# A change to a kernel

A Trainium2 kernel in raw Bass. Each change is traced through the code before it is run; then its result is given, and at the end why.

## The inputs

From the reference program:

~~~python
kernel_name = 'mk_seq_postln_d1_jaxref_r4_c0add1'
_drawn_inputs = setup_inputs
def setup_inputs(seed: int=0):
    np.random.seed(seed)
    _w = jnp.asarray
    def _L0_attn_setup():
        import jax, jax.numpy as jnp
        import numpy as np
        HIDDEN = 256
        STATE = 16
        BATCH = 4
        SEQ = 1024
        LN_EPS = 1e-05
        key = jax.random.key(seed)
        k_x, k_a, k_b, k_c, k_d = jax.random.split(key, 5)
        x = jax.random.normal(k_x, (BATCH, SEQ, HIDDEN), dtype=jnp.float32)
        A = jax.random.normal(k_a, (STATE, STATE), dtype=jnp.float32) * 0.1
        B = jax.random.normal(k_b, (STATE, HIDDEN), dtype=jnp.float32) * 0.1
        C = jax.random.normal(k_c, (HIDDEN, STATE), dtype=jnp.float32) * 0.1
        D = jax.random.normal(k_d, (HIDDEN, HIDDEN), dtype=jnp.float32) * 0.1
        gamma = jnp.ones((HIDDEN,), dtype=jnp.float32)
        beta = jnp.zeros((HIDDEN,), dtype=jnp.float32)
        return {'x': x, 'A': A, 'B': B, 'C': C, 'D': D, 'gamma': gamma, 'beta': beta}
    _L0_attn_in = _L0_attn_setup()
    def _L0_ffn_setup():
        import jax, jax.numpy as jnp
        import numpy as np
        BLOCK = 16
        _GRID = jnp.array([0.0, 0.5, 1.0, 1.5, 2.0, 3.0, 4.0, 6.0], dtype=jnp.float32)
        _MID = jnp.array([0.25, 0.75, 1.25, 1.75, 2.5, 3.5, 5.0], dtype=jnp.float32)
        def fp4_quant_dequant(x):
            shape = x.shape
            xb = x.reshape(shape[:-1] + (shape[-1] // BLOCK, BLOCK))
            scale = jnp.max(jnp.abs(xb), axis=-1, keepdims=True) / 6.0
            scale = jnp.maximum(scale, jnp.float32(1e-12))
            xn = xb / scale
            idx = jnp.searchsorted(_MID, jnp.abs(xn))
            q = _GRID[idx] * jnp.sign(xn) * scale
            return q.reshape(shape)
        def fp4_linear(x, w):
            xq = fp4_quant_dequant(x)
            wq = fp4_quant_dequant(w)
            return jnp.einsum('bsk,nk->bsn', xq, wq)
        key = jax.random.key(seed)
        k1, k2, k3, k4 = jax.random.split(key, 4)
        H, I = (256, 704)
        x = jax.random.normal(k1, (4, 1024, H), dtype=jnp.float32)
        w_gate = jax.random.normal(k2, (I, H), dtype=jnp.float32) * 0.02
        w_up = jax.random.normal(k3, (I, H), dtype=jnp.float32) * 0.02
        w_down = jax.random.normal(k4, (H, I), dtype=jnp.float32) * 0.02
        return {'x': x, 'w_gate': w_gate, 'w_up': w_up, 'w_down': w_down}
    _L0_ffn_in = _L0_ffn_setup()
    _d = {'L0_attn_x': _L0_attn_in['x'], 'L0_attn_A': _L0_attn_in['A'], 'L0_attn_B': _L0_attn_in['B'], 'L0_attn_C': _L0_attn_in['C'], 'L0_attn_D': _L0_attn_in['D'], 'L0_attn_gamma': _L0_attn_in['gamma'], 'L0_attn_beta': _L0_attn_in['beta'], 'L0_ffn_w_gate': _L0_ffn_in['w_gate'], 'L0_ffn_w_up': _L0_ffn_in['w_up'], 'L0_ffn_w_down': _L0_ffn_in['w_down']}
    _x0 = _d['L0_attn_x']
    _d['L0_attn_x'] = jax.random.normal(jax.random.fold_in(jax.random.key(seed), 1), (4, 2048, 256), dtype=_x0.dtype)
    del _x0
    return _d
def setup_inputs(seed=0):
    import zlib
    import numpy as np
    out = dict(_drawn_inputs(seed))
    spreads = {'L0_attn_gamma': (1.0, 0.2), 'L0_attn_beta': (0.0, 0.1)}
    factors = {}
    for name, (base, spread) in spreads.items():
        noise = np.random.default_rng([zlib.crc32(name.encode()), seed]).standard_normal(out[name].shape)
        drawn = base * np.exp(spread * noise) if base else spread * noise
        out[name] = jnp.asarray(drawn.astype(out[name].dtype))
    for name, factor in factors.items():
        out[name] = (out[name] * factor).astype(out[name].dtype)
    return out
~~~

## The kernel

This version passes the check below. Parts that the changes do not touch are left out, as marked.

~~~python
from contextlib import ExitStack
import concourse.bass as bass
from concourse import mybir
F32 = mybir.dt.float32
F32R = mybir.dt.float32r
ALU = mybir.AluOpType
ACT = mybir.ActivationFunctionType
AX_X = mybir.AxisListType.X
P = 128
CHUNK = 8
SUPER = 8
BLOCK = 16
# ... lines 13 to 18 left out
def ssm_fp4_ffn(nc, x, A, B, C, D, gamma, beta, w_gate, w_up, w_down, out):
# ... lines 20 to 42 left out
    NKD = len(KD)
# ... lines 44 to 49 left out
    W_GROUPS = [(0, "gu", 0, 2), (1, "gu", 2, 2), (1, "gu", 4, 2), (2, "gu", 6, 2), (2, "gu", 8, 1),
                (3, "gu", 9, 2), (4, "dA", 0, 0), (4, "dB", 0, 0), (5, "dA", 1, 0), (5, "dB", 1, 0)]
# ... lines 52 to 58 left out
    with ExitStack() as ctx:
        def sb(name, shape, dt=F32):
            return ctx.enter_context(nc.sbuf_tensor(name, shape, dt))
        def bank(name):
            return ctx.enter_context(nc.psum_tensor(name, [P, 512], F32))
        def sem(name):
            return ctx.enter_context(nc.semaphore(name))
        ident = sb("ident", [P, P])
        neg_half = sb("neg_half", [P, 1])
        eps = sb("eps", [P, 1])
        unread = sb("unread", [P, 1])
# ... lines 70 to 92 left out
        carry = sb("carry", [N, BATCH, SPB + 1])
        enter = sb("enter", [P, SUPERS])
        FREE = 2 * W_COLS
        scratch = sb("scratch", [P, FREE + 17 * H])
        wX = scratch[:, 0:W_COLS]
        wM = scratch[:, W_COLS:2 * W_COLS]
        wAm = sb("wAm", [P, 3, W_COLS // BLOCK])
        wTwice = sb("wTwice", [P, KH, P])
        def view(at, width, copies):
            assert at + width <= FREE + 17 * H
            part = scratch[:, at:at + width]
            return part if copies == 1 else part.rearrange("p (b k) -> p b k", b=copies)
        DOWN = WG_ROWS * H
        x1 = view(0, CHUNK * H, CHUNK)
        hAm = view(CHUNK * H, 4 * FB, 4)
        hSc = view(CHUNK * H + 4 * FB, 4 * FB, 4)
        hRc = view(CHUNK * H + 8 * FB, 4 * FB, 4)
        outTile = view(DOWN, RING * H, RING)
        hTail = view(DOWN + RING * H, 2 * P, 2)
        silu = view(W_COLS, 2 * FF, 2)
        hx = view(W_COLS + 2 * FF, 2 * FF, 2)
        hq = view(W_COLS + DOWN, 2 * FF, 2)
        xTile = view(FREE, RING * H, RING)
        xb = view(FREE + 4 * H, RING * H, RING)
        x1p = view(FREE + 8 * H, RING * H, RING)
        xq = view(FREE + 12 * H, 2 * H, 2)
        xm = view(FREE + 14 * H, 2 * H, 2)
        junk = view(FREE + 16 * H, H, 1)
        assert CHUNK * H + 12 * FB <= DOWN and 4 * FF <= DOWN
        xtHi = sb("xtHi", [P, 2, KH, P], F32R)
        xtLo = sb("xtLo", [P, 2, KH, P], F32R)
        htHi = sb("htHi", [P, 2, NKD, P], F32R)
        htLo = sb("htLo", [P, 2, NKD, P], F32R)
        xtTile = sb("xtTile", [P, RING, KH, P])
        stTile = sb("stTile", [P, RING, P], F32R)
        tHi = sb("tHi", [P, 2, KH, P], F32R)
        tLo = sb("tLo", [P, 2, KH, P], F32R)
        qPad = htHi[:, :, 0:SUPER // 2, :].bitcast(F32)
        cHi = xtHi[0:N, 0, :, :].rearrange("p c k -> p (c k)")
        cLo = xtLo[0:N, 0, :, :].rearrange("p c k -> p (c k)")
        nr2t = sb("nr2t", [P, CHUNK]); nr3t = sb("nr3t", [P, CHUNK])
        ms1 = sb("ms1", [P, CHUNK]); ve1t = sb("ve1t", [P, CHUNK]); rs1 = sb("rs1", [P, CHUNK])
        sum2 = sb("sum2", [P, CHUNK]); nm2t = sb("nm2t", [P, CHUNK]); ss2 = sb("ss2", [P, CHUNK])
        ve2t = sb("ve2t", [P, CHUNK]); rs2 = sb("rs2", [P, CHUNK])
        sum3 = sb("sum3", [P, CHUNK]); nm3t = sb("nm3t", [P, CHUNK]); ss3 = sb("ss3", [P, CHUNK])
        ve3t = sb("ve3t", [P, CHUNK]); rs3 = sb("rs3", [P, CHUNK])
        xAm = sb("xAm", [P, 4, HB]); xSc = sb("xSc", [P, 4, HB]); xRc = sb("xRc", [P, 4, HB])
        gu = ctx.enter_context(nc.psum_tensor("gu", [P, 3 * 512], F32))
        yb = bank("yb")
        turned = ctx.enter_context(nc.psum_tensor("turned", [P, 2 * 512], F32))
        grid = ctx.enter_context(nc.psum_tensor("grid", [P, 2 * 512], F32))
        GU_CUTS = [(0, 512), (512, 1024), (1024, GU)]
        amH = gu[:, GU:GU + FB]
        xt = turned[:, 0:H]
        ht = turned[:, H:H + NKD * P]
        db = turned[:, 512:512 + H]
        hm = grid[:, 0:FF]
        pwBank = gu[:, 0:512]
        gBank = [gu[:, 512:1024], grid[:, 0:512]]
        xtBank = [[yb[:, 0:512], gu[:, 1024:1536]], [grid[:, 0:512], gu[:, 1024:1536]]]
        dBank = turned[:, 512:1024]
        cBank = turned[:, 0:512]
        wbanks = [turned[:, 0:512], grid[:, 512:1024]]
        fBank = [gu[:, 512:1024], turned[:, 512:1024]]
        chainBank = [gu[:, 0:512], grid[:, 0:512]]
# ... lines 158 to 164 stand in the diff
        s_sums = sem("s_sums"); s_sumc = sem("s_sumc"); s_local = sem("s_local"); s_tDiag = sem("s_tDiag"); s_tMat = sem("s_tMat"); s_dc = sem("s_dc"); s_last = sem("s_last"); s_wzero = sem("s_wzero"); s_wtwice = sem("s_wtwice")
        s_link = [sem("s_link0"), sem("s_link1")]; s_linkc = [sem("s_linkc0"), sem("s_linkc1")]
        s_st_ps = sem("s_st_ps"); s_sthi = sem("s_sthi"); s_states = sem("s_states")
        s_wmax = sem("s_wmax"); s_wsum = sem("s_wsum"); s_wam = sem("s_wam"); s_wxn = sem("s_wxn"); s_wm = sem("s_wm"); s_wg = sem("s_wg")
        s_wq = sem("s_wq"); s_wt = sem("s_wt"); s_whi = sem("s_whi"); s_wlo = sem("s_wlo")
        s_ld = [sem(f"s_ld{r}") for r in range(RING)]
        s_ldt = [sem(f"s_ldt{r}") for r in range(RING)]
        s_ldx = [sem(f"s_ldx{r}") for r in range(RING)]
        s_st = [sem(f"s_st{r}") for r in range(RING)]
        s_thi = sem("s_thi"); s_tlo = sem("s_tlo")
        s_y = sem("s_y"); s_sq1 = sem("s_sq1"); s_ve1 = sem("s_ve1"); s_pow1 = sem("s_pow1")
        s_nr2 = sem("s_nr2"); s_nr3 = sem("s_nr3")
        s_u = sem("s_u"); s_xb = sem("s_xb"); s_x1p = sem("s_x1p")
        s_nm2 = sem("s_nm2"); s_sq2 = sem("s_sq2"); s_ve2 = sem("s_ve2"); s_pow2 = sem("s_pow2")
        s_x1 = sem("s_x1"); s_amx = sem("s_amx"); s_xnx = sem("s_xnx"); s_mx = sem("s_mx")
        s_gx = sem("s_gx"); s_qx = sem("s_qx"); s_tx = sem("s_tx"); s_xhi = sem("s_xhi"); s_xlo = sem("s_xlo")
        s_gate = sem("s_gate"); s_up = sem("s_up"); s_silu = sem("s_silu"); s_h = sem("s_h")
        s_hi = sem("s_hi"); s_lo = sem("s_lo"); s_t = sem("s_t")
        s_amh = sem("s_amh"); s_xnh = sem("s_xnh"); s_mh = sem("s_mh"); s_gh = sem("s_gh"); s_qh = sem("s_qh")
        s_dn = sem("s_dn")
        s_r = sem("s_r"); s_nm3 = sem("s_nm3"); s_sq3 = sem("s_sq3"); s_ve3 = sem("s_ve3")
        s_pow3 = sem("s_pow3"); s_out = sem("s_out")
        s_xam = sem("s_xam"); s_xsc = sem("s_xsc"); s_xsum = sem("s_xsum")
        s_ham = sem("s_ham"); s_hsc = sem("s_hsc"); s_hsum = sem("s_hsum")
        s_dve = sem("s_dve")
        dve_own = [0]
        x_v = x.rearrange("b (h p t) d -> (b h) p t d", p=P, t=CHUNK)
        out_v = out.rearrange("b (h p t) d -> (b h) p t d", p=P, t=CHUNK)
        def blocks(ap):
            return ap.rearrange("p (b k) -> p b k", k=BLOCK)
        def each_block(ap, n):
            return ap.unsqueeze(2).to_broadcast([P, n, BLOCK])
        PEELED = 2
        def copied(eng, u):
            eng.wait_ge(s_xtc, sum(k not in VECTOR_COPIES for k in range(u + 1)))
            if min(VECTOR_COPIES) <= u:
                eng.wait_ge(s_xtcv, sum(k in VECTOR_COPIES for k in range(u + 1)))
        def run(eng, ops, first):
            last = max(lag for _, lag in ops)
            def step(h, i, inside):
                for op, lag in ops:
                    if inside or 0 <= CHUNK * h + i - lag < TILES:
                        op(h, i - lag)
            for h in range(PEELED):
                for i in range(CHUNK):
                    if CHUNK * h + i >= first:
                        step(h, i, False)
            with eng.Fori(PEELED, HALVES) as h:
                for i in range(CHUNK):
                    step(h, i, True)
            for i in range(last):
                step(HALVES, i, False)
        def done(h, m):
            return h * CHUNK + (m + 1)
        def done_dma(h, m):
            return h * (16 * CHUNK // RING) + 16 * (m // RING + 1)
        def w_target(g, low):
            _, what, k, n = W_GROUPS[g]
            src = wbanks[g % 2]
            if what == "gu":
                dst = (wguLo if low else wguHi)[:, :, k * P:(k + n) * P].rearrange("p c (r k) -> p r c k", k=P)
                return dst, src[:, 0:n * KH * P].rearrange("p (r c k) -> p r c k", r=n, c=KH)
            first = 0 if what == "dA" else KDA
            return ((wdLo if low else wdHi)[:, first:first + KDA, k * P:(k + 1) * P],
                    src[:, 0:KDA * P].rearrange("p (c k) -> p c k", k=P))
# ... lines 230 to 243 left out
        def down_bank(h, m):
            return yb[:, 0:H] if is_late(h, m) else db
# ... lines 246 to 254 left out
        def as_f32(ap):
            return ap.bitcast(F32)
# ... lines 257 to 264 left out
        def _(sp):
# ... lines 266 to 297 left out
            sp.wait_ge(s_pad, 1)
            for q, part_ in enumerate((cHi, cLo, cHi)):
                sp.dma_start(as_f32(cStack[N * q:N * q + N, :]), as_f32(part_)).then_inc(s_cstack, 16)
            load_x(4)
            load_x(5)
            sp.wait_ge(s_qpad0, 1)
            for c in range(SUPER):
                r = SUPER - 1 - c
                sp.dma_start(qPad[N * r:N * r + N, c // 4, c % 4, :],
                             qRev[:, 0:CHUNK, :].rearrange("p a n -> p (a n)")).then_inc(s_qpad, 16)
# ... lines 308 to 319 left out
            def load_states(h, m):
# ... lines 321 to 328 left out
                for q, part_ in enumerate((statesHi, statesHi, statesLo)):
                    if isinstance(tile, int) and tile == 0 and q % 2 == 0:
                        sp.wait_ge(s_states if q else s_sthi, 1)
                    sp.dma_start(as_f32(stTile[N * q:N * q + N, r, :]), as_f32(part_[rows, cols])).then_inc(s_ld[r], 16)
# ... lines 333 to 356 left out
        def _(pool):
            nc.gpsimd.memset(neg_half[:, :], -0.5).then_inc(s_half, 1)
            nc.gpsimd.memset(ident[:, :], 0.0).then_inc(s_const, 1)
# ... lines 360 to 363 left out
            pool.wait_ge(s_const, 1)
            nc.gpsimd.affine_select(out=ident[:, :], in_=ident[:, :], compare_op=ALU.not_equal, fill=1.0,
                                    base=0, pattern=[[-1, P]], channel_multiplier=1).then_inc(s_const, 1)
            pool.wait_ge(s_const, 2)
            nc.gpsimd.tensor_copy(tMat[:, :], ident[:, :]).then_inc(s_tDiag, 1)
            nc.gpsimd.memset(qPad, 0.0).then_inc(s_qpad0, 1)
            nc.gpsimd.memset(as_f32(cStack[:, :]), 0.0)
            nc.gpsimd.memset(as_f32(stTile[:, :, :]), 0.0).then_inc(s_pad, 1)
# ... lines 372 to 389 left out
            def w_twice():
                pool.wait_ge(s_wlo, len(W_GROUPS))
                nc.gpsimd.tensor_copy(wdHi[REST:P, NKD - 1, :], as_f32(wdLo[REST:P, NKD - 1, :])).then_inc(s_wzero, 1)
                nc.gpsimd.tensor_copy(wdLo[0:REST, NKD - 1, :], as_f32(wdHi[0:REST, NKD - 1, :])).then_inc(s_wzero, 1)
                pool.wait_ge(s_wzero, 2)
                nc.gpsimd.memset(as_f32(wdLo[REST:P, NKD - 1, :]), 0.0).then_inc(s_wzero, 1)
# ... lines 396 to 410 left out
            def t_lo(h, m):
                pool.wait_ge(s_thi, done(h, m))
                nc.gpsimd.tensor_tensor(tLo[:, m % 2, :, :], tile_columns(h, m), as_f32(tHi[:, m % 2, :, :]),
# ... lines 414 to 511 left out
        def _(act):
# ... lines 513 to 531 left out
            act.wait_ge(s_half, 1)
            nc.scalar.activation(unread[:, :], neg_half[:, :], ACT.Silu)
            act.wait_ge(s_const, 2)
            def pw_init():
                act.wait_ge(s_small, 32)
                nc.scalar.copy(power[:, 0, :], aRaw[:, :]).then_inc(s_pwc, 1)
                nc.scalar.copy(qRev[:, CHUNK, :], ident[0:N, 0:N]).then_inc(s_pwc, 1)
                nc.scalar.copy(sRev[:, SUPER, :], ident[0:N, 0:N]).then_inc(s_pwc, 1)
# ... lines 540 to 550 left out
            def sums_copy(p):
                act.wait_ge(s_sums, BPP * (p + 1))
                nc.scalar.copy(as_f32(statesHi[:, p * 512:(p + 1) * 512]), fBank[p][:, :]).then_inc(s_sumc, 1)
# ... lines 554 to 559 left out
            def mean_square(h, m):
                j = m % CHUNK
                act.wait_ge(s_y, done(h, m))
                nc.scalar.activation(yb[:, H:2 * H], yb[:, 0:H], ACT.Square, scale=1.0 / 16.0,
# ... lines 564 to 598 left out
            def silu_gate(h, m):
                act.wait_ge(s_gate, done(h, m))
                nc.scalar.activation(silu[:, m % 2, :], gu[:, 0:FF], ACT.Silu).then_inc(s_silu, 1)
# ... lines 602 to 720 left out
            nr2(0, 0)
            norm2(0, 0)
            sums_copy(1)
            w_hi(8)
            nm2(0, 1)
            sq2(0, 1)
            last_states(1)
            x_abs(0, 0)
            ve2(0, 1)
            mean_square(0, 2)
            w_hi(9)
            ve1(0, 2)
            nr2(0, 1)
            t_hi(0, 4)
            norm2(0, 1)
            x_hi(0, 0)
            nm2(0, 2)
            sq2(0, 2)
            ve2(0, 2)
            mean_square(0, 3)
            x_abs(0, 1)
            t_hi(0, 5)
            ve1(0, 3)
            nr2(0, 2)
            norm2(0, 2)
            silu_gate(0, 0)
            nm2(0, 3)
            x_hi(0, 1)
            sq2(0, 3)
            x_abs(0, 2)
            ve2(0, 3)
            mean_square(0, 4)
            t_hi(0, 6)
            ve1(0, 4)
            nr2(0, 3)
            norm2(0, 3)
            silu_gate(0, 1)
            nm2(0, 4)
            x_hi(0, 2)
            sq2(0, 4)
            x_abs(0, 3)
            ve2(0, 4)
            nr2(0, 4)
            norm2(0, 4)
            h_abs(0, 0)
            mean_square(0, 5)
            t_hi(0, 7)
            ve1(0, 5)
            states_hi(1)
            h_abs(0, 1)
            silu_gate(0, 2)
            nm2(0, 5)
            x_abs(0, 4)
            h_hi(0, 0)
            mean_square(0, 6)
            sq2(0, 5)
            ve1(0, 6)
            ve2(0, 5)
            x_hi(0, 3)
            run(act, [(norm3, 11), (nm3, 9), (sq3, 9), (nr2, 3), (norm2, 3), (t_hi, 0), (h_hi, 7), (h_abs, 6),
                      (silu_gate, 5), (nm2, 2), (x_hi, 4), (sq2, 2), (nr3, 10), (ve2, 2), (mean_square, 1),
                      (x_abs, 3), (ve1, 1), (ve3, 9)], FILLED["act"])
        @block.vector
        def _(dve):
            def own(ins):
# ... lines 786 to 791 stand in the diff
                own(nc.vector.tensor_reduce(csum[:, 0:KH], dBank.rearrange("p (c k) -> p c k", c=KH), AX_X, ALU.add))
                own(nc.vector.tensor_scalar(csum[:, KH:2 * KH], csum[:, 0:KH], -1.0 / H, None, ALU.mult))
                for c in range(KH):
                    bias = csum[:, KH + c:KH + c + 1]
                    own(nc.vector.tensor_scalar(dHi[:, c, :], dBank[:, c * H:(c + 1) * H], bias, None, ALU.add))
                    ins = nc.vector.scalar_tensor_tensor(out=dLo[:, c, :], in0=dBank[:, c * H:(c + 1) * H], scalar=bias,
                                                         in1=as_f32(dHi[:, c, :]), op0=ALU.add, op1=ALU.subtract)
                ins.then_inc(s_dDone, 1)
                dve.wait_ge(s_dT, 2)
                own(nc.vector.tensor_reduce(csum[0:N, 0:1], cBank[0:N, 0:H], AX_X, ALU.add))
                own(nc.vector.tensor_scalar(csum[0:N, 1:2], csum[0:N, 0:1], -1.0 / H, None, ALU.mult))
                own(nc.vector.tensor_scalar(cHi, cBank[0:N, 0:H], csum[0:N, 1:2], None, ALU.add))
                nc.vector.scalar_tensor_tensor(out=cLo, in0=cBank[0:N, 0:H], scalar=csum[0:N, 1:2], in1=as_f32(cHi),
                                               op0=ALU.add, op1=ALU.subtract).then_inc(s_dDone, 1)
            def xt_copy(u):
                dve.wait_ge(s_xt, u + 1)
                nc.vector.tensor_copy(x_columns(u), xtBank[u // 16][u % 2]).then_inc(s_xtcv, 1)
            def w_max(k):
                at, n = W_PIECES[k]
                b0, nb = at // BLOCK, n // BLOCK
                for q, (first, count) in enumerate(((0, 1), (1, 3), (2, 1), (4, 1))):
                    if k == first:
                        dve.wait_ge(s_wload[q], 16 * count)
                nc.vector.tensor_reduce(wAm[:, 0, b0:b0 + nb], blocks(wX[:, at:at + n]), AX_X, ALU.max,
                                        apply_absolute_value=True).then_inc(s_wmax, 1)
            def w_recip(k):
                at, n = W_PIECES[k]
                b0, nb = at // BLOCK, n // BLOCK
                am, sc, up_ = (wAm[:, q, b0:b0 + nb] for q in range(3))
                dve.wait_ge(s_wmax, k + 1)
                nc.vector.tensor_scalar(sc, am, SIXTH, MIN_SCALE, ALU.mult, ALU.max)
                own(nc.vector.tensor_scalar(up_, am, SIXTH_UP, MIN_SCALE, ALU.mult, ALU.max))
                nc.vector.reciprocal(am, up_).then_inc(s_wam, 1)
            def w_sum(k):
                at, n = W_PIECES[k]
                wx, wm = wX[:, at:at + n], wM[:, at:at + n]
                dve.wait_ge(s_wm, k + 1)
                nc.vector.scalar_tensor_tensor(out=wx, in0=wm, scalar=LEAST, in1=wx, op0=ALU.max,
                                               op1=ALU.add).then_inc(s_wsum, 1)
            def w_grid(k):
                at, n = W_PIECES[k]
                wx, wm = wX[:, at:at + n], wM[:, at:at + n]
                dve.wait_ge(s_wsum, k + 1)
                nc.vector.scalar_tensor_tensor(out=wm, in0=wm, scalar=LEAST, in1=wx, op0=ALU.max,
                                               op1=ALU.subtract, reverse1=True).then_inc(s_wg, 1)
            def w_lo(g):
                dve.wait_ge(s_whi, g + 1)
                hi, _ = w_target(g, 0)
                dst, src = w_target(g, 1)
                nc.vector.tensor_tensor(dst, src, as_f32(hi), ALU.subtract).then_inc(s_wlo, 1)
            def link(p, k):
                bank_ = chainBank[p]
                ent = enter[:, p * SPP:(p + 1) * SPP]
                mine = carry[:, p * BPP:(p + 1) * BPP, :]
                dve.wait_ge(s_link[p], k + 1)
                if k == 0:
                    ins = nc.vector.tensor_copy(ent, bank_[:, 0:SPP])
                elif k == 1:
                    dve.wait_ge(s_last, p + 1)
                    ins = nc.vector.tensor_tensor(mine[:, :, 1:], by_batch(bank_[0:N, 0:SPP]),
                                                  last_chunks(p, SUPER - 1), ALU.add)
                elif k < ROUNDS + 2:
                    d = 2 ** (k - 2)
                    ins = nc.vector.tensor_tensor(mine[:, :, 1 + d:], mine[:, :, 1 + d:],
                                                  by_batch(bank_[0:N, 0:SPP])[:, :, 0:SPB - d], ALU.add)
# ... lines 857 to 859 left out
            def states_lo(p):
                dve.wait_ge(s_sthi, p + 1)
                cols = slice(p * 512, (p + 1) * 512)
                nc.vector.tensor_tensor(statesLo[:, cols], fBank[p][:, :], as_f32(statesHi[:, cols]),
                                        ALU.subtract).then_inc(s_states, 1)
            def scale_gamma(h, m):
# ... lines 866 to 869 left out
                nc.vector.scalar_tensor_tensor(out=yb[:, 0:H], in0=yb[:, 0:H], scalar=rs1[:, j:j + 1],
                                               in1=gamma_b[:, :], op0=ALU.mult, op1=ALU.mult).then_inc(s_u, 1)
            def add_x(h, m):
# ... lines 873 to 875 left out
                nc.vector.scalar_tensor_tensor(out=x1p[:, r, :], in0=yb[:, 0:H], scalar=1.0, in1=xb[:, r, :],
# ... lines 877 to 899 left out
            def x_lo(h, m):
                dve.wait_ge(s_xhi, done(h, m))
                nc.vector.tensor_tensor(xtLo[:, m % 2, :, :].rearrange("p c k -> p (c k)"), xt,
                                        as_f32(xtHi[:, m % 2, :, :]).rearrange("p c k -> p (c k)"),
                                        ALU.subtract).then_inc(s_xlo, 1)
            def times_up(h, m):
                dve.wait_ge(s_silu, done(h, m))
                dve.wait_ge(s_up, done(h, m))
                nc.vector.tensor_tensor(hx[:, m % 2, :], silu[:, m % 2, :], gu[:, FF:GU], ALU.mult).then_inc(s_h, 1)
# ... lines 909 to 942 left out
            def h_lo(h, m):
                if not is_last(h, m):
                    dve.wait_ge(s_hi, done(h, m))
                if is_last(h, m):
                    for k in range(2):
                        dve.wait_ge(s_hi, part(h, m, k))
                        part_ = slice(KDA * k, KDA * (k + 1))
                        nc.vector.tensor_tensor(htLo[:, m % 2, part_, :].rearrange("p c k -> p (c k)"), last_ht[k],
                                                as_f32(htHi[:, m % 2, part_, :]).rearrange("p c k -> p (c k)"),
                                                ALU.subtract).then_inc(s_lo, 1)
                    return
                nc.vector.tensor_tensor(htLo[:, m % 2, :, :].rearrange("p c k -> p (c k)"), ht,
                                        as_f32(htHi[:, m % 2, :, :]).rearrange("p c k -> p (c k)"),
# ... lines 956 to 1021 left out
            x_recip(0, 0)
            w_lo(8)
            x_sum(0, 0)
            x_grid(0, 0)
            w_lo(9)
            link(1, 0)
            scale_gamma(0, 2)
            x_max(0, 1)
            add_x(0, 2)
            x_scale(0, 1)
            x_lo(0, 0)
            x_recip(0, 1)
            link(1, 1)
            x_sum(0, 1)
            x_grid(0, 1)
            link(1, 2)
            scale_gamma(0, 3)
            x_max(0, 2)
            add_x(0, 3)
            x_scale(0, 2)
            x_recip(0, 2)
            x_lo(0, 1)
            times_up(0, 0)
            link(1, 3)
            x_sum(0, 2)
            h_max(0, 0)
            x_grid(0, 2)
            h_scale(0, 0)
            link(1, 4)
            h_recip(0, 0)
            x_max(0, 3)
            scale_gamma(0, 4)
            x_scale(0, 3)
            add_x(0, 4)
            link(1, 5)
            x_recip(0, 3)
            x_lo(0, 2)
            times_up(0, 1)
            link(1, 6)
            h_max(0, 1)
            x_sum(0, 3)
            h_scale(0, 1)
            link(1, 7)
            x_grid(0, 3)
            h_recip(0, 1)
            x_max(0, 4)
            h_sum(0, 0)
            x_scale(0, 4)
            h_grid(0, 0)
            x_recip(0, 4)
            states_lo(1)
            scale_gamma(0, 5)
            h_sum(0, 1)
            add_x(0, 5)
            h_grid(0, 1)
            times_up(0, 2)
            h_lo(0, 0)
            x_sum(0, 4)
            h_max(0, 2)
            x_lo(0, 3)
            h_scale(0, 2)
            h_recip(0, 2)
            add_x1(0, 0)
            run(dve, [(x_grid, 2), (scale_gamma, 0), (x_max, 1), (add_x, 0), (x_scale, 1), (h_lo, 5), (x_recip, 1),
                      (h_sum, 4), (times_up, 3), (h_grid, 4), (x_lo, 2), (h_max, 3), (add_x1, 5), (h_scale, 3),
# ... lines 1087 to 1096 stand in the diff
                    for k in range(KH):
                        ins = nc.tensor.transpose(dBank[:, c * H + k * P:c * H + (k + 1) * P],
                                                  dRaw[:, k, c * P:(c + 1) * P], ident[:, :])
                ins.then_inc(s_dT, 1)
                for k in range(KH):
                    ins = nc.tensor.transpose(cBank[0:N, k * P:(k + 1) * P], cRaw[:, k, :], ident[:, :])
                ins.then_inc(s_dT, 1)
            def pw(e):
                return power[:, 2 * e, :]
            def pwT(e):
                return power[:, 2 * e + 1, :]
            def powers(e):
                pe.wait_ge(s_pwc, POWER_COPIES[e])
                if e == 0:
                    nc.tensor.transpose(pwBank[0:N, 0:N], aRaw[:, :], ident[0:N, 0:N]).then_inc(s_pw, 1)
                    return
                nc.tensor.matmul(pwBank[0:N, 0:N], pwT(e - 1), pw(e - 1), start=True, stop=True)
                ins = nc.tensor.matmul(pwBank[0:N, N:2 * N], pw(e - 1), pwT(e - 1), start=True, stop=True)
                if e <= LOG_C + LOG_S:
                    rev, e0 = (qRev, e) if e <= LOG_C else (sRev, e - LOG_C)
                    n_new = 2 ** (e0 - 1)
                    ins = nc.tensor.matmul(pwBank[0:N, 2 * N:(2 + n_new) * N], pw(e - 1),
                                           rev[:, CHUNK - n_new:CHUNK, :].rearrange("p a n -> p (a n)"),
                                           start=True, stop=True)
                ins.then_inc(s_pw, 1)
            def g_products():
                pe.wait_ge(s_pwc, POWER_COPIES[LOG_C + 1])
                for c in range(KH):
                    nc.tensor.matmul(gBank[c][:, 0:2 * N], bRaw[:, c * P:(c + 1) * P],
                                     qRev[:, CHUNK - 1:CHUNK + 1, :].rearrange("p a n -> p (a n)"),
                                     start=True, stop=True).then_inc(s_g, 1)
            def x_transposes(u):
                h, t = u // 4, 2 * (u % 4)
                if u % 4 == 0:
                    pe.wait_ge(s_xload[h], 16)
                if u == 16:
                    pe.wait_ge(s_gc, KH)
                if u >= 2:
                    copied(pe, u - 2)
                to = xtBank[u // 16][u % 2]
                for q in range(2 * KH):
                    ins = nc.tensor.transpose(to[:, q * P:(q + 1) * P], xT[:, h, t + q // KH, q % KH, :], ident[:, :])
                ins.then_inc(s_xt, 1)
            def w_transposes(g):
                piece, what, k, n = W_GROUPS[g]
                pe.wait_ge(s_wq, piece + 1)
                if g == 0:
                    pe.wait_ge(s_dDone, 2)
                if g >= 2:
                    pe.wait_ge(s_wlo, g - 1)
                to = wbanks[g % 2]
                if what == "gu":
                    for q in range(n * KH):
                        at = k * H + q * P
                        ins = nc.tensor.transpose(to[:, q * P:(q + 1) * P], wM[:, at:at + P], ident[:, :])
                else:
                    for q, row in enumerate(KD[:KDA] if what == "dA" else KD[KDA:]):
                        at = WG_ROWS * H + k * FF + row
                        if row + P <= FF:
                            ins = nc.tensor.transpose(to[:, q * P:(q + 1) * P], wM[:, at:at + P], ident[:, :])
                            continue
                        pe.wait_ge(s_wtwice, k + 1)
                        ins = nc.tensor.transpose(to[:, q * P:(q + 1) * P], wTwice[:, k, :], ident[:, :])
                ins.then_inc(s_wt, 1)
            def pair_sums(b):
# ... lines 1162 to 1176 left out
            def chunk_states(p):
                pe.wait_ge(s_sumc, p + 1)
                pe.wait_ge(s_tMat, 16 * (CHUNK // 2 - 1))
                nc.tensor.matmul(fBank[p][:, :], tMat[:, :], as_f32(statesHi[:, p * 512:(p + 1) * 512]),
# ... lines 1181 to 1183 left out
            def link(p, k):
                to = chainBank[p]
                mine = carry[:, p * BPP:(p + 1) * BPP, :]
                if k == 0:
# ... lines 1188 to 1190 left out
                    for c in range(SUPER - 1):
                        ins = nc.tensor.matmul(to[:, 0:SPP], flat(sRev[:, 2 + c:2 + c + SUPER, :]), last_chunks(p, c),
# ... lines 1193 to 1196 left out
                if k == 1:
                    nc.tensor.matmul(to[0:N, 0:SPP], pwT(LOG_C), enter[0:N, p * SPP:(p + 1) * SPP],
                                     start=True, stop=True).then_inc(s_link[p], 1)
                elif k < ROUNDS + 2:
                    pe.wait_ge(s_pwc, POWER_COPIES[LOG_C + LOG_S + k - 1])
                    nc.tensor.matmul(to[0:N, 0:SPP], pwT(LOG_C + LOG_S + k - 2), mine[:, :, 1:],
                                     start=True, stop=True).then_inc(s_link[p], 1)
                elif k == ROUNDS + 2:
                    nc.tensor.matmul(to[:, 0:SPP], flat(sRev[:, 1:1 + SUPER, :]), mine[:, :, 0:SPB],
                                     start=True, stop=True).then_inc(s_link[p], 1)
                else:
                    pe.wait_ge(s_qpad, 16 * SUPER)
                    cols = fBank[p][:, :].rearrange("p (s c) -> p s c", c=SUPER)
                    for c in range(SUPER):
                        ins = nc.tensor.matmul(cols[:, :, c], qPad[:, c // 4, c % 4, :], enter[:, p * SPP:(p + 1) * SPP],
                                               start=False, stop=True, skip_group_check=True)
                    ins.then_inc(s_st_ps, 1)
            def split_products(to, terms, first=True, last=True):
                passes = [(l, r) for (lh, ll), (rh, rl) in terms for l, r in ((lh, rh), (lh, rl), (ll, rh))]
                for q, (l, r) in enumerate(passes):
                    ins = nc.tensor.matmul(to, l, r, start=(first and q == 0), stop=(last and q == len(passes) - 1))
                return ins
            def layer(h, m):
                r = m % RING
                tile = h * CHUNK + m
                if isinstance(tile, int) and tile == 0:
                    copied(pe, 15)
                    pe.wait_ge(s_cstack, 48)
                pe.wait_ge(s_tlo, done(h, m))
                pe.wait_ge(s_ld[r], 3 * done_dma(h, m))
                if not isinstance(tile, int) or tile >= 1:
                    pe.wait_ge(s_x1p, done(h, m - 1))
                nc.tensor.matmul(yb[:, 0:H], stTile[:, r, :], cStack[:, :], start=True, stop=False)
                split_products(yb[:, 0:H], [((tHi[:, m % 2, c, :], tLo[:, m % 2, c, :]), (dHi[:, c, :], dLo[:, c, :]))
                                            for c in range(KH)], first=False).then_inc(s_y, 1)
            def x_turn(h, m):
                tile = h * CHUNK + m
                pe.wait_ge(s_qx, done(h, m))
                if not isinstance(tile, int) or tile >= 3:
                    pe.wait_ge(s_lo, done(h, m - 3))
                elif tile == 0:
                    pe.wait_ge(s_wlo, len(W_GROUPS))
                for c in range(KH):
                    ins = nc.tensor.transpose(xt[:, c * P:(c + 1) * P], xm[:, m % 2, c * P:(c + 1) * P], ident[:, :])
                ins.then_inc(s_tx, 1)
            def ffn_up(k):
                first, last = GU_CUTS[k]
                def op(h, m):
                    tile = h * CHUNK + m
                    if k == 0:
                        pe.wait_ge(s_xlo, done(h, m))
                    if not isinstance(tile, int) or tile >= 1:
                        pe.wait_ge([s_silu, s_h, s_hsc][k], done(h, m - 1))
                    elif k == 0:
                        pe.wait_ge(s_linkc[0], LINKS - 1)
                        pe.wait_ge(s_pwc, POWER_COPIES[SQUARES])
                    elif k == 1:
                        pe.wait_ge(s_states, 1)
                    else:
                        copied(pe, GROUPS - 1)
                    ins = split_products(gu[:, first:last],
                                         [((xtHi[:, m % 2, c, :], xtLo[:, m % 2, c, :]),
                                           (wguHi[:, c, first:last], wguLo[:, c, first:last])) for c in range(KH)])
                    if k >= 1:
                        ins.then_inc([s_gate, s_up][k - 1], 1)
# ... lines 1262 to 1275 stand in the diff
                    if not is_late(h, m - 1):
                        pe.wait_ge(s_r, done(h, m - 1))
                else:
                    pe.wait_ge(s_states, PAIRS)
                if isinstance(tile, int) and tile + 2 >= TILES:
                    pe.wait_ge(s_xlo, TILES)
                else:
                    pe.wait_ge(s_xlo, done(h, m + 2))
                for q, row in enumerate(KD):
                    rows = hq[:, m % 2, row:row + P] if q < NKD - 1 else hTail[:, m % 2, :]
                    if is_last(h, m):
                        if q == KDA:
                            ins.then_inc(s_t, 1)
                            pe.wait_ge(s_qh, part(h, m, 1))
                            if is_last(h, m - 1):
                                pe.wait_ge(s_lo, part(h, m - 1, 1))
                        at = q % KDA * P
                        ins = nc.tensor.transpose(last_ht[q // KDA][:, at:at + P], rows, ident[:, :])
                        continue
                    ins = nc.tensor.transpose(ht[:, q * P:(q + 1) * P], rows, ident[:, :])
                ins.then_inc(s_t, 1)
            def ffn_down(h, m):
                tile = h * CHUNK + m
                if isinstance(tile, int) and tile == 0:
                    pe.wait_ge(s_wzero, 3)
                to = down_bank(h, m)
                if is_late(h, m):
                    pe.wait_ge(s_x1p, TILES)
# ... lines 1304 to 1310 stand in the diff
                if is_last(h, m):
                    split_products(to, terms[0:KDA], last=False)
                    pe.wait_ge(s_lo, part(h, m, 1))
                    split_products(to, terms[KDA:], first=False, last=False)
                else:
                    split_products(to, terms, last=False)
                nc.tensor.matmul(to, htHi[:, m % 2, NKD - 1, :], wdHi[:, NKD - 1, :], start=False, stop=False)
# ... lines 1318 to 1338 stand in the diff
            powers(6)
            x_transposes(4)
            x_transposes(5)
            powers(7)
            x_transposes(6)
            x_transposes(7)
            powers(8)
            powers(9)
            pair_sums(0)
            powers(10)
            x_transposes(8)
            x_transposes(9)
            x_transposes(10)
            x_transposes(11)
            w_transposes(0)
            x_transposes(12)
            x_transposes(13)
            x_transposes(14)
            x_transposes(15)
            pair_sums(1)
            w_transposes(1)
            chunk_states(0)
            x_transposes(16)
            w_transposes(2)
# ... lines 1363 to 1379 stand in the diff
            pair_sums(2)
            w_transposes(4)
            x_transposes(24)
            x_transposes(25)
            w_transposes(5)
            x_transposes(26)
            x_transposes(27)
            w_transposes(6)
            layer(0, 0)
            x_transposes(28)
            x_transposes(29)
            w_transposes(7)
            x_transposes(30)
            x_transposes(31)
# ... lines 1394 to 1405 stand in the diff
            gu1(0, 0)
            x_turn(0, 1)
            gu2(0, 0)
            link(1, 3)
            layer(0, 4)
            gu0(0, 1)
            link(1, 4)
            gu1(0, 1)
            link(1, 5)
            x_turn(0, 2)
            gu2(0, 1)
            link(1, 6)
            gu0(0, 2)
            link(1, 7)
            layer(0, 5)
            link(1, 8)
            gu1(0, 2)
            gu2(0, 2)
            h_turn(0, 0)
            layer(0, 6)
            x_turn(0, 3)
            ffn_down(0, 0)
            gu0(0, 3)
            run(pe, [(h_turn, 6), (gu1, 4), (gu2, 4), (x_turn, 3), (layer, 0), (ffn_down, 6), (gu0, 3)], FILLED["pe"])
_INS = ['L0_attn_x', 'L0_attn_A', 'L0_attn_B', 'L0_attn_C', 'L0_attn_D', 'L0_attn_gamma', 'L0_attn_beta',
        'L0_ffn_w_gate', 'L0_ffn_w_up', 'L0_ffn_w_down']
_OUTS = [((4, 2048, 256), 'float32')]
def kernel(**inputs):
    import numpy as _np
    import concourse.bacc as _bacc
    from concourse import mybir as _mybir
    from concourse.bass_utils import run_bass_kernel_spmd as _run
    nc = _bacc.Bacc("TRN2", target_bir_lowering=False, num_devices=1)
    arrays, args = {}, []
    for name in _INS:
        a = _np.ascontiguousarray(inputs[name])
        arrays[f"in_{name}_dram"] = a
        args.append(nc.dram_tensor(f"in_{name}_dram", a.shape, _mybir.dt.from_np(a.dtype), kind="ExternalInput").ap())
    for i, (shape, dtype) in enumerate(_OUTS):
        dt = _mybir.dt.from_np(_np.dtype(dtype))
        args.append(nc.dram_tensor(f"out_{i}_dram", shape, dt, kind="ExternalOutput").ap())
    ssm_fp4_ffn(nc, *args)
    r = _run(nc, [arrays], core_ids=[0])
    got = tuple(r.results[0][f"out_{i}_dram"] for i in range(len(_OUTS)))
    return got[0]
~~~

## The check

Each version is built for the chip and then run in the instruction-level simulator with its race detector on. The run must end, and the outputs must be finite and agree with the reference within bounds. A version can fail by a data race, a semaphore race, a deadlock, NaN or inf, wrong values, a read of memory that it has not written, or a refusal by the build. The simulator fills memory that was never written with NaN and refuses most reads of bytes that still belong to an earlier tile.

## Change 1, to the kernel above

~~~diff
--- before.py
+++ after.py
@@ -158,7 +158,7 @@
         s_small = sem("s_small"); s_bcast = sem("s_bcast")
         s_wload = [sem(f"s_wload{q}") for q in range(4)]
         s_xload = [sem(f"s_xload{h}") for h in range(HALVES)]
-        s_const = sem("s_const"); s_half = sem("s_half"); s_qpad0 = sem("s_qpad0"); s_qpad = sem("s_qpad"); s_cstack = sem("s_cstack"); s_pad = sem("s_pad")
+        s_const = sem("s_const"); s_half = sem("s_half"); s_ones = sem("s_ones"); s_qpad0 = sem("s_qpad0"); s_qpad = sem("s_qpad"); s_cstack = sem("s_cstack"); s_pad = sem("s_pad")
         s_dT = sem("s_dT"); s_dDone = sem("s_dDone")
         s_pw = sem("s_pw"); s_pwc = sem("s_pwc"); s_g = sem("s_g"); s_gc = sem("s_gc")
         s_xt = sem("s_xt"); s_xtc = sem("s_xtc"); s_xtcv = sem("s_xtcv")
@@ -786,6 +786,7 @@
                 dve_own[0] += 1
                 ins.then_inc(s_dve, 1)
                 dve.wait_ge(s_dve, dve_own[0])
+            nc.vector.memset(as_f32(htLo[:, 0, 0, :]), 1.0).then_inc(s_ones, 1)
             dve.wait_ge(s_const, 2)
             def d_prep():
                 dve.wait_ge(s_dT, 1)
@@ -1087,10 +1088,10 @@
                       (x_sum, 1), (h_recip, 3)], FILLED["dve"])
         @block.tensor
         def _(pe):
-            pe.wait_ge(s_const, 2)
-            def busy(n):
+            ones = as_f32(htLo[:, 0, 0, :])
+            def unread(n, to, what=ident[:, :]):
                 for _ in range(n):
-                    nc.tensor.matmul(wbanks[1][:, 0:P], ident[:, :], ident[:, :], start=True, stop=True)
+                    nc.tensor.matmul(to[:, 0:P], what, what, start=True, stop=True)
             def d_and_c():
                 pe.wait_ge(s_dc, 32)
                 for c in range(KH):
@@ -1262,14 +1263,11 @@
                 return op
             def is_ending(h, m):
                 return isinstance(h, int) and h * CHUNK + m >= TILES - 3
-            def unread(to):
-                for _ in range(4):
-                    nc.tensor.matmul(to[:, 0:P], ident[:, :], ident[:, :], start=True, stop=True)
             def h_turn(h, m):
                 tile = h * CHUNK + m
                 if is_ending(h, m) and tile >= TILES - 2:
                     pe.wait_ge(s_silu, TILES)
-                    unread(gu)
+                    unread(4, gu)
                 pe.wait_ge(s_qh, part(h, m, 0) if is_last(h, m) else done(h, m))
                 if not isinstance(tile, int) or tile >= 1:
                     pe.wait_ge(s_lo, part(h, m - 1, 0) if is_last(h, m - 1) else done(h, m - 1))
@@ -1304,7 +1302,7 @@
                     if is_late(h, m - 1):
                         pe.wait_ge(s_r, done(h, m - 1))
                 if is_ending(h, m):
-                    unread(to)
+                    unread(4, to)
                 pe.wait_ge(s_lo, part(h, m, 0) if is_last(h, m) else done(h, m))
                 terms = [((htHi[:, m % 2, q, :], htLo[:, m % 2, q, :]), (wdHi[:, q, :], wdLo[:, q, :]))
                          for q in range(NKD - 1)]
@@ -1318,21 +1316,25 @@
                 nc.tensor.matmul(to, htLo[:, m % 2, NKD - 1, :], wdLo[:, NKD - 1, :], start=False,
                                  stop=True).then_inc(s_dn, 1)
             gu0, gu1, gu2 = (ffn_up(k) for k in range(3))
-            busy(10)
+            pe.wait_ge(s_ones, 1)
+            unread(12, wbanks[1], ones)
+            pe.wait_ge(s_const, 2)
             d_and_c()
             powers(0)
-            busy(1)
+            unread(1, wbanks[1])
+            unread(1, wbanks[1])
             powers(1)
-            busy(1)
+            unread(1, wbanks[1])
+            unread(1, wbanks[1])
             powers(2)
-            busy(1)
+            unread(1, wbanks[1])
             powers(3)
-            busy(1)
+            unread(1, wbanks[1])
             g_products()
             x_transposes(0)
             x_transposes(1)
             powers(4)
-            busy(1)
+            unread(1, wbanks[1])
             powers(5)
             x_transposes(2)
             x_transposes(3)
@@ -1363,17 +1365,25 @@
             link(0, 0)
             x_transposes(17)
             x_transposes(18)
+            unread(1, yb)
             link(0, 1)
             w_transposes(3)
+            unread(1, yb)
             link(0, 2)
             x_transposes(19)
+            unread(1, yb)
             link(0, 3)
             x_transposes(20)
+            unread(1, yb)
             link(0, 4)
+            unread(1, yb)
             link(0, 5)
+            unread(2, yb)
             link(0, 6)
             x_transposes(21)
+            unread(1, yb)
             link(0, 7)
+            unread(1, yb)
             x_transposes(22)
             x_transposes(23)
             link(0, 8)
@@ -1394,12 +1404,14 @@
             layer(0, 1)
             pair_sums(3)
             w_transposes(8)
+            unread(2, gu)
             chunk_states(1)
             layer(0, 2)
             w_transposes(9)
             link(1, 0)
             x_turn(0, 0)
             link(1, 1)
+            unread(3, gu)
             layer(0, 3)
             gu0(0, 0)
             link(1, 2)
~~~

### Trace

1. Diff in order.
   - A semaphore `s_ones` is added.
   - The vector block opens with a memset of `as_f32(htLo[:, 0, 0, :])` to 1.0, which increments `s_ones`.
   - On the tensor block, the leading wait on `s_const` and `busy` go. `unread(n, to, what)` replaces `busy` and the old `unread(to)`, and `ones` names the `htLo` slice.
   - `h_turn` and `ffn_down` call `unread(4, ...)`.
   - The start becomes a wait on `s_ones`, 12 matmuls of ones into `wbanks[1]`, a wait on `s_const`, then `d_and_c`. Single fillers into `wbanks[1]` follow between the powers, two instead of one in two places.
   - Fillers into `yb` go between link(0,0) and x_transposes(22).
   - `unread(2, gu)` goes before `chunk_states(1)`, and `unread(3, gu)` after link(1,1).

2. Names. `unread` is also the SBUF tensor `sb("unread", [P, 1])`, which the scalar block reads. The new def is local to the tensor function, as the removed one was, so the scalar block's closure keeps the tensor. The old `unread(to)` calls were `unread(gu)` and `unread(to)`; both now pass 4 first, the same count as the old `range(4)`. `busy` has no printed caller left. The default `what=ident[:, :]` is evaluated when the def runs, after `ident` exists.

3. Who owns the `htLo` bytes early? `htLo` is its own `sb(...)`. The printed view beside it, `qPad`, lies on `htHi[:, :, 0:4, :]`, and `cHi`, `cLo` lie on `xtHi`, `xtLo`. The gpsimd memset of `qPad` and the sync DMAs into it therefore miss `htLo`. Tensors in the omitted lines 70 to 92 are declared before `htLo` exists and cannot be views of it.

4. Is `ones` written before it is read? The vector memset is the first instruction of its block and waits for nothing. The tensor queue has `pe.wait_ge(s_ones, 1)` before `unread(12, wbanks[1], ones)`. There is one increment in all, carried by the memset itself, and one wait for 1. No other increment can meet it.

5. Is `ones` overwritten while TensorE reads it? The next writer is `h_lo(0, 0)`, which writes `htLo[:, 0, :, :]` after `dve.wait_ge(s_hi, done(0, 0))`, that is `s_hi >= 1`. That value comes from the scalar `h_hi(0, 0)`, which takes its input from the `h_turn(0, 0)` transposes that raise `s_t`. Those sit on the tensor queue long after the 12 fillers, and the Trainium skill's tensor engine page says matmuls start and complete in program order. The write comes after the reads. `ffn_down` then reads `htLo` only after `s_lo`, so no 1.0 leaks into a product.

6. Operand legality. Both operands of the filler are fp32, [128, 128], contraction 128, output 128 fp32 = 512 bytes in one bank. The memset through a bitcast is fp32 in SBUF, the same form as `memset(as_f32(cStack[:, :]), 0.0)`. The later fp32r reads see what `h_lo` writes.

7. Does moving the `s_const` wait expose a read of `ident`? Only `ones` matmuls precede it. `d_and_c`, `powers(0)` and each default filler come after `pe.wait_ge(s_const, 2)`, when the affine_select has finished.

8. `wbanks[1]` = `grid[:, 512:1024]`, columns 512 to 639 written. Near it, `gBank[1]`, `xtBank[1][0]` and `chainBank[1]` are `grid[:, 0:512]`, another bank. The first data there is `w_transposes(1)`, after the last such filler, before `powers(5)`. No ScalarE or VectorE instruction can be reading it yet, since their reads follow `s_wt`.

9. `yb` fillers, the riskier ones: `xtBank[0][0]` is `yb`, so copies of even u from 0 to 14 read this bank on ScalarE or VectorE. Can the copy of u = 14 still run at `unread(1, yb)`? `x_transposes(16)` precedes `link(0, 0)` and does `copied(pe, u - 2)` = `copied(pe, 14)`. That waits for `s_xtc` at the count of scalar copies in 0..14 and `s_xtcv` at the vector ones. `x_transposes(17)` and `(18)` then wait for 15 and 16. All reads of `yb` are complete before the first filler.

10. After them: transposes u = 16..31 use `grid` bank 0 and `gu` bank 2. The next writer of `yb` is `layer(0, 0)`, on the same queue, with `start=True`. `mean_square(0, 0)` waits for `s_y`. The fillers fall between whole calls, and the chain of phase 0 is in `gu` bank 0, so the zero region of `yb` touches no open group. `fBank` 0 and 1 are `gu` bank 1 and `turned` bank 1, also separate.

11. `gu` fillers write `gu[:, 0:128]`, bank 0, shared by `pwBank` and `chainBank[0]`. Two kinds of reader must be finished.
   - Power copies: `link(0, 6)` waits for `POWER_COPIES[LOG_C + LOG_S + 5]`. With `CHUNK` and `SUPER` both 8, the two logs are 3 and the index is 11, the copies after `powers(10)`, the last power. It is earlier on the queue than the fillers.
   - Chain reads: the last chain result is `link(0, 7)`, which VectorE's link step reads to complete `enter`. `link(0, 8)` reads `enter[:, p * SPP:(p + 1) * SPP]` for the eight products, so it needs that step. The wait is in the omitted lines 1193 to 1196 and cannot be quoted. The printed consumer needs it for its data, and the passing version runs race-free with that matmul. `gu0(0, 0)` names `s_linkc[0] >= LINKS - 1` again, but after the fillers.

12. Does `unread(2, gu)` damage accumulation? `link(0, 8)` adds with `start=False` in `gu` bank 1; the skill's PSUM page says a start clears only the 2 KiB bank with the output, here bank 0. `chunk_states(1)` is in `turned` bank 1. For `unread(3, gu)`, phase 1 links run in `grid` bank 0. `gu0(0, 0)` restarts bank 0 afterward, and `silu_gate(0, 0)` waits for `s_gate`. `amH` starts at column 1408, bank 2.

13. Deadlock: the only new wait is on `s_ones`, fed by an instruction without waits. Fillers carry no increments, so every existing count stands. One more semaphore stays under the 256 on the core, of which some are reserved.

14. Weighing: no fault was found. The riskiest new access is the first filler into `yb`, closed by `copied(pe, 14)` in `x_transposes(16)`. Next is `gu` bank 0, where the data need of `link(0, 8)` for `enter` closes it, with the wait itself unseen. The forecast is that the version passes.

Verdict before the run: it passes the check (chance of passing: 93 in 100).

### Result

The version passed the check. It also gave the right result on a Trainium2 chip.

## Why change 1 passed

A near version failed with a data race:

~~~text
RaceCondition: Single-core race (core 0)
WRITE(htLo) without proper synchronization with prior op READ(htLo) which is PE instruction #4, but this WRITE is only synchronized with PE instructions through #0.
Prior Instruction I-3245 :  PE Matmult out=[dt.float32@grid_set+512:[[1024, 128], [1, 128]]] in=[dt.float32@htLo_set:[[1536, 128], [1, 128]], dt.float32@htLo_set:[[1536, 128], [1, 128]]] start_tensor_calc=True stop_tensor_calc=True tile_size=(128, 128) tile_position=(0, 0) 
Current Instruction I-2219 : DVE Memset out=[dt.float32@htLo_set:[[1536, 128], [1, 128]]] mode=Const constant=1065353216  update:S[s_ones]++1
~~~

From that version to this one:

~~~diff
--- before.py
+++ after.py
@@ -1090,7 +1090,7 @@
         def _(pe):
             ones = as_f32(htLo[:, 0, 0, :])
-            def unread(n, to):
+            def unread(n, to, what=ident[:, :]):
                 for _ in range(n):
-                    nc.tensor.matmul(to[:, 0:P], ones, ones, start=True, stop=True)
+                    nc.tensor.matmul(to[:, 0:P], what, what, start=True, stop=True)
             def d_and_c():
                 pe.wait_ge(s_dc, 32)
@@ -1317,5 +1317,6 @@
                                  stop=True).then_inc(s_dn, 1)
             gu0, gu1, gu2 = (ffn_up(k) for k in range(3))
-            unread(12, wbanks[1])
+            pe.wait_ge(s_ones, 1)
+            unread(12, wbanks[1], ones)
             pe.wait_ge(s_const, 2)
             d_and_c()
~~~

The easiest place to break is the early `htLo` slice. The vector queue opens with `nc.vector.memset(as_f32(htLo[:, 0, 0, :]), 1.0).then_inc(s_ones, 1)`, and TensorE starts by reading those bytes in 12 fillers. VectorE and TensorE run independently, and a read must be ordered after the write. `pe.wait_ge(s_ones, 1)` before `unread(12, wbanks[1], ones)` does that.

The near version lacks this wait. Its message names the pair: I-3245, a PE matmul reading `htLo_set` into `grid_set+512`, which is `wbanks[1]`, against I-2219, the DVE memset that updates `s_ones`. The memset incremented a semaphore that its TensorE start did not wait for. `pe.wait_ge(s_const, 2)` is met by gpsimd work and says nothing about the memset.

The later overwrite is `h_lo`, which waits for `s_hi`. That wait comes long after the 12 reads, through `h_turn` and `h_hi` (the latter's body is left out). The moved `s_const` wait still stands before every `ident` matmul.

The fillers' outputs also stay clear: `x_transposes(16)` does `copied(pe, 14)` before the first one into `yb`, and `layer(0, 0)` starts that bank afresh. For `gu` bank 0 the chain wait is in left-out lines; the race-free run covers it.

The trace in hindsight. The forecast was right. Step 4 decided it: one increment on the memset and one TensorE wait before the 12 fillers, exactly the wait whose absence the near version's message reports. Step 2 is false where it says of the tensor `unread` "which the scalar block reads": `nc.scalar.activation(unread[:, :], neg_half[:, :], ACT.Silu)` has it as the output, so the scalar block writes it; the name finding still holds. Step 11 rested on left-out lines for the wait before `link(0, 8)` and argued partly from data need; the race-free run settles that doubt in the simulator. Step 5 relied on the unprinted body of `h_hi` for its input and increment.

To carry over. When filler matmuls are moved to an operand that another engine initialises, check that a wait on the TensorE queue before the first filler covers that write, as the wait on the write's own semaphore does here; an increment nobody waits for orders nothing.
